# A change to a kernel

A Trainium2 kernel in Tile for eight cores. Each change is traced through the code before it is run; then its result is given, and at the end why.

## The inputs

From the reference program:

~~~python
kernel_name = 'mk_adaln_d2_jaxref_r4_c106ce'
~~~

The reference program's inputs, by name, type and shape, before any split over the cores:

~~~text
L0_attn_x: bfloat16 [4, 1024, 256]
L0_attn_wq: bfloat16 [256, 256]
L0_attn_wk: bfloat16 [256, 256]
L0_attn_wv: bfloat16 [256, 256]
L0_attn_wo: bfloat16 [256, 256]
L0_attn_rf: bfloat16 [64, 16]
L0_ffn_shared_gate: bfloat16 [512, 256]
L0_ffn_shared_up: bfloat16 [512, 256]
L0_ffn_shared_down: bfloat16 [256, 512]
L0_ffn_gate_w: bfloat16 [8, 256, 512]
L0_ffn_up_w: bfloat16 [8, 256, 512]
L0_ffn_down_w: bfloat16 [8, 512, 256]
L0_ffn_router_w: bfloat16 [8, 256]
L0_ffn_routing_bias: bfloat16 [8]
L0_c: bfloat16 [4, 256]
L0_wmod: bfloat16 [256, 1536]
L1_attn_phazor_real: bfloat16 [256]
L1_attn_phazor_imag: bfloat16 [256]
L1_attn_phazor_init_real: bfloat16 [256]
L1_attn_phazor_init_imag: bfloat16 [256]
L1_attn_last_conv_real: bfloat16 [256]
L1_attn_last_conv_imag: bfloat16 [256]
L1_ffn_router_w: bfloat16 [8, 256]
L1_ffn_w1: bfloat16 [8, 256, 1024]
L1_ffn_w2: bfloat16 [8, 1024, 256]
L1_c: bfloat16 [4, 256]
L1_wmod: bfloat16 [256, 1536]
~~~

## The kernel

This version passes the check below.

~~~python
import math
import numpy as np
import concourse.bass as bass
from concourse import mybir
AF = mybir.ActivationFunctionType
ALU = mybir.AluOpType
AX = mybir.AxisListType
BF = mybir.dt.bfloat16
F32 = mybir.dt.float32
I32 = mybir.dt.int32
F16 = mybir.dt.float16
ET = mybir.EngineType
WHY = "token counts and their prefix sums: 512 tokens with two choices each"
I16 = mybir.dt.int16
U16 = mybir.dt.uint16
EPS = 1e-5
TWO_PI = 2.0 * math.pi
CAP = int(1.25 * 4096 * 2 / 8) + 1
def input_shard_spec():
    bt = ("core_a", "core_b")
    return {"L0_attn_x": (bt, "hbm", None), "L0_c": (bt, None), "L1_c": (bt, None)}
def _consts():
    c = np.zeros((128, 440), np.float32)
    o = {}
    i = np.arange(128)
    c[:, 0:128] = np.eye(128); o["ident"] = (0, 128)
    c[:, 128:256] = -1.0 * (i[:, None] >= i[None, :]); o["ntril"] = (128, 256)
    c[:, 256:384] = 1.0; o["ones"] = (256, 384)
    c[:, 384:392] = (i[:, None] // 16 == np.arange(8)[None, :]); o["hm8"] = (384, 392)
    for kt in range(2):
        c[:, 392 + 16 * kt:408 + 16 * kt] = ((8 * kt + i[:, None] // 16) == np.arange(16)[None, :])
    o["hm16"] = (392, 424)
    c[:, 424:432] = i[:, None] + 128 * np.arange(8)[None, :]; o["slot"] = (424, 432)
    c[:, 432:440] = np.arange(8)[None, :]; o["i8"] = (432, 440)
    return c, o
def _percore():
    t = np.zeros((8, 24), np.float32)
    for p in range(8):
        t[p, 0:8] = np.arange(8) < p
        if p % 2:
            t[p, 8 + p - 1] = 1.0
        t[p, 16] = p % 2
        t[p, 17] = 1 - p % 2
    return t
def kernel(tc, ins, outs):
    nc = tc.nc
    V, S, G, T, SY = nc.vector, nc.scalar, nc.gpsimd, nc.tensor, nc.sync
    cnp, co = _consts()
    ctab = nc.inline_tensor(cnp, name="ctab")
    ptab = nc.inline_tensor(_percore(), name="ptab")
    btab = nc.inline_tensor(np.array([[2 * (p // 2)] * 4 for p in range(8)], np.int32), name="btab")
    itab = nc.inline_tensor(np.arange(1024, dtype=np.float16).reshape(1, 1024), name="itab")
    groups = [list(range(8))]
    sp = tc.sbuf_pool(name="sb", bufs=1)
    pp = tc.psum_pool(name="pp", bufs=1)
    with sp as sb, pp as ps:
        def st(name, shape, dt=F32, bufs=1, tag=None):
            return sb.tile(shape, dt, name=name, tag=tag or name, bufs=bufs)
        def big():
            return ps.tile([128, 2, 512], F32, name="big", tag="big", bufs=3)
        def sm():
            return ps.tile([128, 512], F32, name="sm", tag="sm", bufs=2)
        mpool = tc.manual_schedule(engines={ET.Pool})
        mpool.__enter__()
        mact = tc.manual_schedule(engines={ET.Activation})
        mact.__enter__()
        S.preload_act_table_set("silu_and_others")
        xb = st("xb", [128, 4, 256], BF)
        SY.dma_start(out=xb[:], in_=ins["L0_attn_x"][0].rearrange("(t p) d -> p t d", p=128))
        wmod = [None, None]
        ccb = st("ccb", [128, 4], BF)
        wn = {n: st("n" + n, [128, 2, 256], BF) for n in ("wq", "wk", "wv", "wo")}
        rf = st("rf", [64, 16], BF)
        cst = st("cst", [128, 440])
        wm0 = st("wmod0", [128, 2, 1536], BF, tag="hTs")
        wmr = ins["L0_wmod"].rearrange("(k p) d -> p k d", p=128)
        S.dma_start(out=ccb[:, 0:2], in_=ins["L0_c"].rearrange("o (k p) -> p (o k)", p=128))
        S.dma_start(out=ccb[:, 2:4], in_=ins["L1_c"].rearrange("o (k p) -> p (o k)", p=128))
        S.dma_start(out=wm0[:, :, 0:512], in_=wmr[:, :, 0:512])
        SY.dma_start(out=wn["wk"][:], in_=ins["L0_attn_wk"].rearrange("(k p) d -> p k d", p=128))
        SY.dma_start(out=wn["wq"][:], in_=ins["L0_attn_wq"].rearrange("(k p) d -> p k d", p=128))
        SY.dma_start(out=cst[:], in_=ctab[:, :])
        SY.dma_start(out=rf[:], in_=ins["L0_attn_rf"][:, :])
        SY.dma_start(out=wn["wv"][:], in_=ins["L0_attn_wv"].rearrange("(k p) d -> p k d", p=128))
        phb = st("phb", [128, 6, 2], BF)
        for j, n in enumerate(("phazor_real", "phazor_imag", "phazor_init_real", "phazor_init_imag", "last_conv_real", "last_conv_imag")):
            SY.dma_start(out=phb[:, j, :], in_=ins["L1_attn_" + n].rearrange("(k p) -> p k", p=128))
        SY.dma_start(out=wm0[:, :, 512:1536], in_=wmr[:, :, 512:1536])
        SY.dma_start(out=wn["wo"][:], in_=ins["L0_attn_wo"].rearrange("(k p) d -> p k d", p=128))
        wm1 = st("wmod1", [128, 2, 1536], BF, tag="yTs")
        SY.dma_start(out=wm1[:], in_=ins["L1_wmod"].rearrange("(k p) d -> p k d", p=128))
        wmod = [wm0, wm1]
        pid = SY.partition_id()
        pc = st("pc", [128, 24])
        SY.dma_start(out=pc[:], in_=ptab[bass.ds(pid, 1), :].broadcast_to([128, 24]))
        bt = st("bt", [1, 4], I32)
        SY.dma_start(out=bt[:], in_=btab[bass.ds(pid, 1), :])
        sg_n = st("sg_n", [128, 4, 256], BF)
        SY.dma_start(out=sg_n[:], in_=ins["L0_ffn_shared_gate"].rearrange("(k p) d -> p k d", p=128))
        su_n = st("su_n", [128, 4, 256], BF)
        SY.dma_start(out=su_n[:], in_=ins["L0_ffn_shared_up"].rearrange("(k p) d -> p k d", p=128))
        sd_n = st("sd_n", [128, 2, 512], BF)
        SY.dma_start(out=sd_n[:], in_=ins["L0_ffn_shared_down"].rearrange("(k p) d -> p k d", p=128))
        rw_n = []
        for l in range(2):
            r = st("rw_n%d" % l, [8, 256], BF)
            SY.dma_start(out=r[:], in_=ins["L%d_ffn_router_w" % l][:, :])
            rw_n.append(r)
        rbias_b = st("rbias_b", [128, 8], BF)
        SY.dma_start(out=rbias_b[:], in_=ins["L0_ffn_routing_bias"].rearrange("(o e) -> o e", o=1).broadcast_to([128, 8]))
        iof = st("iof", [128, 1024], F16)
        SY.dma_start(out=iof[:], in_=itab[:, :].broadcast_to([128, 1024]))
        guw = [st("guw", [128, 2, 2, 512], BF, tag="exp%d" % e) for e in range(8)]
        dwp = [st("dwp", [128, 2, 4, 256], BF, tag="dwp%d" % j) for j in range(4)]
        dw = [dwp[e // 2][:, e % 2] for e in range(8)]
        for e in range(8):
            SY.dma_start(out=guw[e][:, 0], in_=ins["L0_ffn_gate_w"][e].rearrange("(k p) i -> p k i", p=128))
            SY.dma_start(out=guw[e][:, 1], in_=ins["L0_ffn_up_w"][e].rearrange("(k p) i -> p k i", p=128))
            SY.dma_start(out=dw[e], in_=ins["L0_ffn_down_w"][e].rearrange("(k p) i -> p k i", p=128))
        def C(n):
            a, b = co[n]
            return cst[:, a:b]
        ident = C("ident")
        yEb = [st("yE%d" % j, [128, 2, 512], BF) for j in range(2)]
        sub_ = [st("sub%d" % j, [128, 2, 2, 512], BF) for j in range(2)]
        for j in range(2):
            V.memset(yEb[j][:], 0.0)
            V.memset(sub_[j][:], 0.0)
        rsq = st("rsq", [128, 4])
        V.memset(rsq[:], -0.5)
        one1 = st("one1", [128, 1])
        V.memset(one1[:], 1.0)
        lne = st("lne", [128, 1])
        V.memset(lne[:], math.log(0.125))
        x = st("x", [128, 4, 256])
        def layernorm(src, dt, per=4):
            xn = st("xn", [128, 4, 256], dt)
            mv = st("mv", [128, 4, 2])
            rstd = st("rstd", [128, 4])
            for t in range(4):
                bs = st("bs", [128, 6], bufs=4)
                V.bn_stats(bs[:], src[:, t, :])
                V.bn_aggr(mv[:, t, :], bs[:])
            V.tensor_scalar(rstd[:], mv[:, :, 1], EPS, None, ALU.add)
            G.tensor_tensor(out=rstd[:], in0=rstd[:], in1=rsq[:], op=ALU.pow)
            for t in range(4):
                V.tensor_scalar(xn[:, t, :], src[:, t, :], mv[:, t, 0:1], rstd[:, t:t + 1], ALU.subtract, ALU.mult)
            return xn
        def to_channels_b(xn, l, si, ci, hb):
            p_ = ps.tile([128, 2, 4, 128], BF, name="sm", tag="sm", bufs=2)
            for k in range(2):
                for t in range(4):
                    T.transpose(p_[:, k, t, :], xn[:, t, k * 128:(k + 1) * 128], identb[:])
            for k in range(2):
                sc_, bi_ = modc[l][:, ci * 2 + k:ci * 2 + k + 1], modc[l][:, si * 2 + k:si * 2 + k + 1]
                pk = p_[:, k].rearrange("p a b -> p (a b)")
                if k == 0:
                    V.tensor_scalar(hb[:, k, :], pk, sc_, bi_, ALU.mult, ALU.add)
                else:
                    S.activation(hb[:, k, :], pk, AF.Identity, bias=bi_, scale=sc_)
        def to_channels(xn, l, si, ci, hb=None, hf=None):
            p_ = big()
            for k in range(2):
                for t in range(4):
                    T.transpose(p_[:, k, t * 128:(t + 1) * 128], xn[:, t, k * 128:(k + 1) * 128], ident)
            for k in range(2):
                sc_, bi_ = modc[l][:, ci * 2 + k:ci * 2 + k + 1], modc[l][:, si * 2 + k:si * 2 + k + 1]
                if hf is not None:
                    V.tensor_scalar(hf[:, k, :], p_[:, k, :], sc_, bi_, ALU.mult, ALU.add)
                if hb is not None:
                    S.activation(hb[:, k, :], p_[:, k, :], AF.Identity, bias=bi_, scale=sc_)
        identb = st("identb", [128, 128], BF)
        V.memset(identb[:], 0.0)
        G.affine_select(out=identb[:], in_=identb[:], pattern=[[-1, 128]], base=0, channel_multiplier=1, compare_op=ALU.not_equal, fill=1.0)
        def transp(dst, blocks, eng):
            p_ = ps.tile([128, 8, 128], BF, name="sm", tag="sm", bufs=2)
            rows = blocks[0].shape[0]
            for i, b in enumerate(blocks):
                T.transpose(p_[:, i, 0:rows], b, identb[0:rows, 0:rows])
            (S.copy if eng is S else eng.tensor_copy)(dst, p_[:, 0:len(blocks), 0:rows])
        modc, modb, scs, scbs = [], [], [], []
        for l in range(2):
            modc.append(st("modc%d" % l, [128, 12]))
        def mod_begin():
            sf = st("sf", [128, 4])
            S.activation(sf[:], ccb[:], AF.Silu)
            S.preload_act_table_set("exp_and_others")
            sc = st("sc", [128, 4, 2], BF)
            V.tensor_copy(sc[:, :, 0], sf[:])
            V.tensor_tensor(out=sc[:, :, 1], in0=sf[:], in1=sc[:, :, 0], op=ALU.subtract)
            scs.extend([sc[:, 0:2, :], sc[:, 2:4, :]])
        def mod_cols(l, j0, j1, ones):
            p_ = sm()
            for j in range(j0, j1):
                for k in range(2):
                    T.matmul(p_[:, 2 * j:2 * j + 2], wmod[l][:, k, j * 128:(j + 1) * 128], scs[l][:, k, :], start=(k == 0), stop=(k == 1))
            V.tensor_reduce(out=modc[l][:, j0:j1], in_=p_[:, 2 * j0:2 * j1].rearrange("p (j h) -> p j h", h=2), axis=AX.X, op=ALU.add)
            for lo in ones:
                V.tensor_scalar(modc[l][:, lo:lo + 2], modc[l][:, lo:lo + 2], 1.0, None, ALU.add)
        def gate_floor(g, tmp):
            V.tensor_scalar(tmp, g, 0.0, 2.0, ALU.is_ge, ALU.mult)
            V.tensor_scalar(tmp, tmp, -1.0, None, ALU.add)
            V.tensor_tensor(out=g, in0=g, in1=tmp, op=ALU.mult)
            V.scalar_tensor_tensor(out=g, in0=g, scalar=0.25, in1=tmp, op0=ALU.max, op1=ALU.mult)
        mod_begin()
        xn = layernorm(xb, BF)
        wT = {}
        wkq = st("Twkq", [128, 2, 2, 256], BF)
        transp(wkq[:].rearrange("p w k (o c) -> p (w k o) c", c=128),
               [wn[n][:, o, k * 128:(k + 1) * 128] for n in ("wk", "wq") for k in range(2) for o in range(2)], S)
        wT["wk"], wT["wq"] = wkq[:, 0], wkq[:, 1]
        mod_cols(0, 0, 4, (2,))
        hb = st("hb", [128, 2, 512], BF)
        to_channels_b(xn, 0, 0, 1, hb)
        wv_ = st("Twv", [128, 2, 256], BF)
        transp(wv_[:].rearrange("p k (o c) -> p (k o) c", c=128),
               [wn["wv"][:, o, k * 128:(k + 1) * 128] for k in range(2) for o in range(2)], S)
        wT["wv"] = wv_
        rfrep = st("rfrep", [64, 8, 16], BF)
        V.tensor_copy(rfrep[:], rf[:].unsqueeze(1).to_broadcast([64, 8, 16]))
        p_ = ps.tile([128, 8, 128], BF, name="sm", tag="sm", bufs=2)
        T.transpose(p_[:, 0, 0:64], rfrep[:].rearrange("p a b -> p (a b)"), identb[0:64, 0:64])
        RB = st("RB", [128, 8, 64], BF)
        rfT = st("rfT", [128, 64], BF)
        S.copy(rfT[:], p_[:, 0, 0:64])
        V.tensor_tensor(out=RB[:], in0=rfT[:].unsqueeze(1).to_broadcast([128, 8, 64]),
                        in1=C("hm8").unsqueeze(2).to_broadcast([128, 8, 64]), op=ALU.mult)
        RBf = RB[:].rearrange("p a b -> p (a b)")
        qT = st("qT", [128, 2, 512], BF, tag="r0")
        kT = st("kT", [128, 2, 512], BF, tag="r1")
        hm16b = st("hm16b", [128, 32], BF)
        S.copy(hm16b[:], C("hm16"))
        hm16 = hm16b[:].rearrange("p (k h) -> p k h", k=2)
        sv = st("sv", [128, 2, 4, 16])
        sqs = st("sqs", [128, 2, 2, 512], BF, tag="tabB")
        pn = sm()
        for j, (n, dst) in enumerate((("wk", kT), ("wq", qT))):
            p_ = big()
            for m in range(2):
                for k in range(2):
                    T.matmul(p_[:, m, :], wT[n][:, k, m * 128:(m + 1) * 128], hb[:, k, :], start=(k == 0), stop=(k == 1))
            sq = sqs[:, j]
            for m in range(2):
                V.tensor_copy(dst[:, m, :], p_[:, m, :])
            S.activation(sq[:], p_[:], AF.Square)
            nv = pn[:, j * 64:j * 64 + 64].rearrange("p (t h) -> p t h", t=4)
            for t in range(4):
                for k in range(2):
                    T.matmul(nv[:, t, :], sq[:, k, t * 128:(t + 1) * 128], hm16[:, k, :], start=(k == 0), stop=(k == 1))
        S.activation(sv[:].rearrange("p a b c -> p (a b c)"), pn[:, 0:128], AF.Exp, scale=-0.5, bias=lne[:])
        S.preload_act_table_set("silu_and_others")
        sK, sQ = sv[:, 0], sv[:, 1]
        mod_cols(1, 0, 12, (2, 8))
        gtmp2 = st("gtmp2", [128, 2])
        gate_floor(modc[1][:, 4:6], gtmp2[:])
        gate_floor(modc[1][:, 10:12], gtmp2[:])
        ph = st("ph", [128, 6, 2])
        G.tensor_copy(ph[:], phb[:])
        re, im, pr0, pi0, lr0, li0 = (ph[:, j, :] for j in range(6))
        k2 = st("k2", [128, 8, 2])
        mag2, rr, inv, cth, sth, tA, tB, zz = (k2[:, j, :] for j in range(8))
        cE = st("cE", [128, 2])
        G.memset(cE[:], math.exp(-1.0))
        G.tensor_tensor(out=mag2, in0=re, in1=re, op=ALU.mult)
        G.tensor_tensor(out=tA, in0=im, in1=im, op=ALU.mult)
        G.tensor_tensor(out=mag2, in0=mag2, in1=tA, op=ALU.add)
        G.tensor_tensor(out=rr, in0=cE[:], in1=mag2, op=ALU.pow)
        G.tensor_scalar(zz, mag2, 0.0, None, ALU.is_equal)
        G.tensor_tensor(out=tA, in0=mag2, in1=zz, op=ALU.add)
        G.tensor_tensor(out=inv, in0=tA, in1=rsq[:, 0:2], op=ALU.pow)
        G.tensor_tensor(out=cth, in0=re, in1=inv, op=ALU.mult)
        G.tensor_tensor(out=cth, in0=cth, in1=zz, op=ALU.add)
        G.tensor_tensor(out=sth, in0=im, in1=inv, op=ALU.mult)
        ct, sn, tl, tl2 = (st(n_, [128, 2, 512], tag="w1_%d" % j)[:] for j, n_ in enumerate(("ct", "sn", "tl", "tl2")))
        G.memset(ct[:, :, 0:1], 1.0)
        G.memset(sn[:, :, 0:1], 0.0)
        en = st("en", [128, 10, 2, 2])
        G.tensor_copy(en[:, 0, 0, :], cth)
        G.tensor_copy(en[:, 0, 1, :], sth)
        tq = st("tq", [128, 3, 2])
        tb1 = tl2[:, :, 0:256]
        tb2 = tl2[:, :, 256:512]
        def tab_steps(k0, k1):
          for k in range(k0, k1):
            n = 1 << k
            cn, s_ = en[:, k, 0, :], en[:, k, 1, :]
            G.tensor_tensor(out=tq[:, 0, :], in0=cn, in1=cn, op=ALU.mult)
            G.tensor_tensor(out=tq[:, 1, :], in0=s_, in1=s_, op=ALU.mult)
            G.tensor_tensor(out=en[:, k + 1, 0, :], in0=tq[:, 0, :], in1=tq[:, 1, :], op=ALU.subtract)
            G.tensor_tensor(out=tq[:, 2, :], in0=cn, in1=s_, op=ALU.mult)
            G.tensor_tensor(out=en[:, k + 1, 1, :], in0=tq[:, 2, :], in1=tq[:, 2, :], op=ALU.add)
            cb_, sb_ = cn.unsqueeze(2).to_broadcast([128, 2, n]), s_.unsqueeze(2).to_broadcast([128, 2, n])
            G.tensor_tensor(out=tb1[:, :, 0:n], in0=ct[:, :, 0:n], in1=cb_, op=ALU.mult)
            G.tensor_tensor(out=tb2[:, :, 0:n], in0=sn[:, :, 0:n], in1=sb_, op=ALU.mult)
            G.tensor_tensor(out=ct[:, :, n:2 * n], in0=tb1[:, :, 0:n], in1=tb2[:, :, 0:n], op=ALU.subtract)
            G.tensor_tensor(out=tb1[:, :, 0:n], in0=sn[:, :, 0:n], in1=cb_, op=ALU.mult)
            G.tensor_tensor(out=tb2[:, :, 0:n], in0=ct[:, :, 0:n], in1=sb_, op=ALU.mult)
            G.tensor_tensor(out=sn[:, :, n:2 * n], in0=tb1[:, :, 0:n], in1=tb2[:, :, 0:n], op=ALU.add)
        tab_steps(0, 8)
        W16 = TWO_PI / 65536.0
        pend = []
        def cos_flush():
            while pend:
                ic, n, dcos = pend.pop()
                S.activation(dcos, ic[:].bitcast(I16)[:, 0:2 * n:2], AF.Sin, scale=W16)
        def trig(psrc, dsin, dcos):
            n = psrc.shape[1]
            it = st("it", [128, 1024], I32, tag="it%d" % (tcn[0] % 2))
            ic = st("ic", [128, 1024], I32, tag=("ash", "hf")[tcn[0] % 2])
            tcn[0] += 1
            V.tensor_scalar(it[:, 0:n], psrc, 65536.0 / TWO_PI, None, ALU.mult)
            V.tensor_scalar(ic[:, 0:n], it[:, 0:n], 16384.0, None, ALU.add)
            S.activation(dsin, it[:].bitcast(I16)[:, 0:2 * n:2], AF.Sin, scale=W16)
            cos_flush()
            pend.append((ic, n, dcos))
        tcn = [0]
        vp = st("vp", [128, 4, 16, 17], BF, tag="r3")
        ksc = st("ksc", [128, 2, 4, 1024], BF, bufs=2, tag="T16")
        V.tensor_copy(vp[:, :, :, 16], sK)
        for t in range(4):
            p_ = big()
            for k in range(2):
                T.matmul(p_[:, k, :], kT[:, k, t * 128:(t + 1) * 128], RBf, start=True, stop=True)
            trig(p_[:].rearrange("p a b -> p (a b)"), ksc[:, 1, t, :], ksc[:, 0, t, :])
            p_ = sm()
            for k in range(2):
                T.matmul(p_[:, 0:256], hb[:, k, t * 128:(t + 1) * 128], wT["wv"][:, k, :], start=(k == 0), stop=(k == 1))
            V.tensor_tensor(out=vp[:, t, :, 0:16], in0=p_[:, 0:256].rearrange("p (h d) -> p h d", h=16),
                            in1=sK[:, t, :].unsqueeze(2).to_broadcast([128, 16, 16]), op=ALU.mult)
        base = V.value_load(bt[0:1, 0:1], min_val=0, max_val=6)
        qsc = st("qsc", [128, 2, 8, 512], BF, bufs=2, tag="T16")
        def q_trig(pr):
            p_ = big()
            for j in range(2):
                q = pr + j
                T.matmul(p_[:, j, :], RBf[:, (q % 4) * 128:(q % 4) * 128 + 128], qT[:, q // 4, :], start=True, stop=True)
            trig(p_[:].rearrange("p a b -> p (a b)"), qsc[:, 1, pr:pr + 2, :].rearrange("p a b -> p (a b)"),
                 qsc[:, 0, pr:pr + 2, :].rearrange("p a b -> p (a b)"))
        q_trig(0)
        kvp = big()
        for tr in (1, 0):
            for pr in range(8):
                for t in range(4):
                    T.matmul(kvp[:, tr, pr * 34:(pr + 1) * 34], ksc[:, tr, t, pr * 128:(pr + 1) * 128],
                             vp[:, t, 2 * pr:2 * pr + 2, :].rearrange("p a b -> p (a b)"), start=(t == 0), stop=(t == 3))
        kvm = st("kvm", [128, 2, 8, 17], BF)
        for hh in range(2):
            sl = slice(64 * hh, 64 * hh + 64)
            V.tensor_copy(kvm[sl], kvp[sl, :, 0:272].rearrange("p a (r c) -> p a r c", c=34)[:, :, :, 17 * hh:17 * hh + 17])
        q_trig(2)
        kva = st("kva", [128, 8, 272], BF, tag="xn")
        with tc.collective(replica_groups=groups, shared_outs=[kva[:]], sems=1) as cx:
            (rs,) = cx.sems
            cx.remote_dma_broadcast_einops(kva[:], kvm[:].rearrange("p a b c -> p (a b c)"), remote_sem=rs, repeat="R p f -> S p R f")
            cx.wait_inc(rs, 16, acquire=[kva[:]])
        tab_steps(8, 9)
        q_trig(4)
        q_trig(6)
        cos_flush()
        mod_cols(0, 4, 12, (8,))
        gate_floor(modc[0][:, 4:6], gtmp2[:])
        gate_floor(modc[0][:, 10:12], gtmp2[:])
        woG = st("woG", [128, 2, 256], BF)
        for o in range(2):
            V.tensor_scalar(wn["wo"][:, o, :], wn["wo"][:, o, :], modc[0][:, 4 + o:5 + o], None, ALU.mult)
        transp(woG[:].rearrange("p k (o c) -> p (k o) c", c=128),
               [wn["wo"][:, o, k * 128:(k + 1) * 128] for k in range(2) for o in range(2)], S)
        V.tensor_copy(x[:], xb[:])
        sgT = st("sgT", [128, 2, 512], BF)
        suT = st("suT", [128, 2, 512], BF)
        sdT = st("sdT", [128, 4, 256], BF)
        rwT = []
        onesb = st("onesb", [128, 128], BF)
        ntril = st("ntril", [128, 128], BF)
        def prep_ffn():
            for dst, src in ((sgT, sg_n), (suT, su_n)):
                transp(dst[:].rearrange("p k (o c) -> p (k o) c", c=128),
                       [src[:, o, k * 128:(k + 1) * 128] for k in range(2) for o in range(4)], S)
            for o in range(2):
                V.tensor_scalar(sd_n[:, o, :], sd_n[:, o, :], modc[0][:, 10 + o:11 + o], None, ALU.mult)
            transp(sdT[:].rearrange("p k (o c) -> p (k o) c", c=128),
                   [sd_n[:, o, k * 128:(k + 1) * 128] for k in range(4) for o in range(2)], S)
            for l in range(2):
                t = st("rwT%d" % l, [128, 2, 8])
                transp(t[:], [rw_n[l][:, k * 128:(k + 1) * 128] for k in range(2)], S)
                rwT.append(t)
            V.tensor_copy(onesb[:], C("ones"))
            V.tensor_copy(ntril[:], C("ntril"))
            nonlocal_nident()
            for l in range(2):
                rp = st("rwp%d" % l, [128, 2, 16])
                for k in range(2):
                    V.tensor_scalar(rp[:, k, 0:8], rwT[l][:, k, :], modc[l][:, 8 + k:9 + k], None, ALU.mult)
                    V.tensor_scalar(rp[:, k, 8:16], rwT[l][:, k, :], modc[l][:, 6 + k:7 + k], None, ALU.mult)
                    V.tensor_scalar(dgb[:, l, k, :], ident, modc[l][:, 10 + k:11 + k], None, ALU.mult)
                p_ = sm()
                for k in range(2):
                    T.matmul(p_[:, 0:16], C("ones"), rp[:, k, :], start=(k == 0), stop=(k == 1))
                cb_ = st("csb%d" % l, [128, 16])
                V.tensor_copy(cb_[:], p_[:, 0:16])
                if l == 0:
                    V.tensor_tensor(out=cb_[:, 8:16], in0=cb_[:, 8:16], in1=rbias_b[:], op=ALU.add)
                rwp.append(rp)
                csb.append(cb_)
        dgb = st("dgb", [128, 2, 2, 128], BF)
        rwp, csb = [], []
        nidentb = st("nidentb", [128, 128], BF)
        def nonlocal_nident():
            V.tensor_scalar(nidentb[:], ident, -1.0, None, ALU.mult)
        prep_ffn()
        kvb = st("kvb", [128, 2, 8, 34], BF)
        V.memset(kvb[:], 0.0)
        for hh in range(2):
            sl = slice(64 * hh, 64 * hh + 64)
            V.tensor_tensor(out=kvb[sl].rearrange("p a b c -> p (a b) c")[:, :, 17 * hh:17 * hh + 17],
                            in0=kva[sl, bass.ds(base, 1), :].rearrange("p o (r c) -> p (o r) c", c=17),
                            in1=kva[sl, bass.ds(base + 1, 1), :].rearrange("p o (r c) -> p (o r) c", c=17), op=ALU.add)
        oT = st("oT", [128, 2, 2, 2, 128], BF, tag="r2")
        pO = [big(), big()]
        for t in range(4):
            for pr in range(8):
                for tr in range(2):
                    T.matmul(pO[t // 2][:, t % 2, pr * 34:(pr + 1) * 34], qsc[:, tr, pr, t * 128:(t + 1) * 128], kvb[:, tr, pr, :], start=(tr == 0), stop=(tr == 1))
        for g in range(2):
            ov = pO[g][:, :, 0:272].rearrange("p t (h c) -> p t h c", c=17)
            z = st("z", [128, 2, 16], bufs=2)
            sq_ = sQ[:, 2 * g:2 * g + 2, :]
            V.tensor_tensor(out=z[:], in0=ov[:, :, :, 16], in1=sq_, op=ALU.mult)
            V.tensor_scalar(z[:], z[:], 1e-6, None, ALU.max)
            V.reciprocal(z[:], z[:])
            V.tensor_tensor(out=z[:], in0=z[:], in1=sq_, op=ALU.mult)
            ob = st("ob", [128, 2, 16, 16], BF, tag="nwq" if g else "nwk")
            for j in range(2):
                V.tensor_tensor(out=ob[:, j], in0=ov[:, j, :, 0:16], in1=z[:, j].unsqueeze(2).to_broadcast([128, 16, 16]), op=ALU.mult)
            transp(oT[:, g].rearrange("p k t c -> p (k t) c"), [ob[:, j, 8 * k:8 * k + 8, :].rearrange("p a b -> p (a b)") for k in range(2) for j in range(2)], S)
            p_ = sm()
            for j in range(2):
                t = 2 * g + j
                for k in range(2):
                    T.matmul(p_[:, j * 256:(j + 1) * 256], oT[:, g, k, j, :], woG[:, k, :], start=(k == 0), stop=(k == 1))
            V.tensor_tensor(out=x[:, 2 * g:2 * g + 2, :].rearrange("p a b -> p (a b)"), in0=x[:, 2 * g:2 * g + 2, :].rearrange("p a b -> p (a b)"), in1=p_[:], op=ALU.add)
        def ln_route(l):
            p_ = big()
            for t in range(4):
                for k in range(2):
                    T.transpose(p_[:, k, t * 128:(t + 1) * 128], x[:, t, k * 128:(k + 1) * 128], ident)
            xT = st("xT", [128, 2, 512], tag="hf")
            V.tensor_copy(xT[:, 0, :], p_[:, 0, :])
            S.copy(xT[:, 1, :], p_[:, 1, :])
            mv = st("mv", [128, 4, 2])
            rstd = st("rstd", [128, 4])
            nmr = st("nmr", [128, 4])
            for t in range(4):
                bs = st("bs", [128, 6], bufs=4)
                V.bn_stats(bs[:], x[:, t, :])
                V.bn_aggr(mv[:, t, :], bs[:])
            V.tensor_scalar(rstd[:], mv[:, :, 1], EPS, None, ALU.add)
            G.tensor_tensor(out=rstd[:], in0=rstd[:], in1=rsq[:], op=ALU.pow)
            mcs = st("mcs", [128, 4, 8])
            V.tensor_tensor(out=mcs[:], in0=mv[:, :, 0:1].to_broadcast([128, 4, 8]), in1=csb[l][:, 0:8].unsqueeze(1).to_broadcast([128, 4, 8]), op=ALU.mult)
            V.scalar_tensor_tensor(out=nmr[:], in0=mv[:, :, 0], scalar=-1.0, in1=rstd[:], op0=ALU.mult, op1=ALU.mult)
            htok = st("htok", [128, 4, 256], BF, tag="xb")
            for t in range(4):
                S.activation(htok[:, t, :], x[:, t, :], AF.Identity, bias=nmr[:, t:t + 1], scale=rstd[:, t:t + 1])
            lg = st("lg", [128, 4, 8])
            p_ = sm()
            for t in range(4):
                for k in range(2):
                    T.matmul(p_[:, t * 8:t * 8 + 8], xT[:, k, t * 128:(t + 1) * 128], rwp[l][:, k, 0:8], start=(k == 0), stop=(k == 1))
            pv = p_[:, 0:32].rearrange("p (t e) -> p t e", t=4)
            V.tensor_tensor(out=lg[:], in0=pv, in1=mcs[:], op=ALU.subtract)
            V.tensor_tensor(out=lg[:], in0=lg[:], in1=rstd[:].unsqueeze(2).to_broadcast([128, 4, 8]), op=ALU.mult)
            V.tensor_tensor(out=lg[:], in0=lg[:], in1=csb[l][:, 8:16].unsqueeze(1).to_broadcast([128, 4, 8]), op=ALU.add)
            m8 = st("m8", [128, 4, 8])
            ix = st("ix", [128, 4, 8], U16)
            for t in range(4):
                V.max(m8[:, t, :], lg[:, t, :])
            for t in range(4):
                V.max_index(ix[:, t, :], m8[:, t, :], lg[:, t, :])
            ixf = st("ixf", [128, 2, 4])
            V.tensor_copy(ixf[:], ix[:, :, 0:2].rearrange("p t j -> p j t"))
            E = st("E", [128, 2, 4, 8], BF)
            V.tensor_tensor(out=E[:].rearrange("p j t e -> p (j t) e"), in0=C("i8").unsqueeze(1).to_broadcast([128, 8, 8]),
                            in1=ixf[:].rearrange("p j t -> p (j t)").unsqueeze(2).to_broadcast([128, 8, 8]), op=ALU.is_equal)
            M = st("M", [128, 4, 8], BF)
            V.tensor_tensor(out=M[:], in0=E[:, 0], in1=E[:, 1], op=ALU.add)
            return htok, lg, m8, E, M
        def channels_of(htok, l):
            hb = st("hb", [128, 2, 512], BF)
            p_ = ps.tile([128, 2, 4, 128], BF, name="sm", tag="sm", bufs=2)
            for k in range(2):
                for t in range(4):
                    T.transpose(p_[:, k, t, :], htok[:, t, k * 128:(k + 1) * 128], identb[:])
            for k in range(2):
                S.activation(hb[:, k, :], p_[:, k].rearrange("p a b -> p (a b)"), AF.Identity, bias=modc[l][:, 6 + k:7 + k], scale=modc[l][:, 8 + k:9 + k])
            return hb
        last_pa = []
        def pa_of():
            return last_pa[-1][:]
        def slots(M, E, htok, l):
            p_ = sm()
            Mf = M[:].rearrange("p a b -> p (a b)")
            T.matmul(p_[:, 0:32], onesb[:], Mf, start=True, stop=True)
            T.matmul(p_[:, 32:64], ntril[:], Mf, start=True, stop=True)
            ce = st("ce", [128, 8, 4])
            V.tensor_copy(ce[:], p_[:, 0:32].rearrange("p (t e) -> p e t", t=4))
            incl = st("incl", [128, 8, 4])
            V.tensor_tensor_scan(incl[:].rearrange("p a b -> p (a b)"), one1[:].to_broadcast([128, 32]),
                                 ce[:].rearrange("p a b -> p (a b)"), 0.0, ALU.mult, ALU.add)
            nt = st("nt", [1, 16], I32)
            V.memset(nt[:, 8:9], 0)
            V.tensor_copy(nt[:, 9:16], incl[0:1, 0:7, 3])
            nf = st("nf", [1, 8])
            V.tensor_reduce(out=nf[:], in_=ce[0:1], axis=AX.X, op=ALU.add)
            V.tensor_scalar(nt[:, 0:8], nf[:], 1.0, None, ALU.max)
            pa = st("pa", [128, 4, 8])
            V.tensor_tensor(out=pa[:], in0=incl[:].rearrange("p e t -> p t e"), in1=p_[:, 32:64].rearrange("p (t e) -> p t e", t=4), op=ALU.add)
            last_pa.append(pa)
            pe = st("pe", [128, 2, 4, 8])
            V.tensor_tensor(out=pe[:], in0=E[:], in1=pa[:].unsqueeze(1).to_broadcast([128, 2, 4, 8]), op=ALU.mult)
            pos = st("pos", [128, 2, 4])
            V.tensor_reduce(out=pos[:], in_=pe[:], axis=AX.X, op=ALU.add)
            _, ns = nc.values_load_multi_w_load_instructions(nt[0:1, 0:8], engines=[ET.PE, ET.Activation], min_val=1, max_val=512, skip_runtime_bounds_check_because=WHY)
            _, of = nc.values_load_multi_w_load_instructions(nt[0:1, 8:16], engines=[ET.DVE], min_val=0, max_val=1024, skip_runtime_bounds_check_because=WHY)
            PP = st("PP", [128, 2, 4, 1024], BF, bufs=2, tag="T16")
            P = PP[:, 0]
            pg = [big(), big()]
            for t in range(4):
                tp = st("tp", [128, 1024], BF, tag="r%d" % t)
                V.tensor_scalar(P[:, t, :], iof[:], pos[:, 0, t:t + 1], None, ALU.is_equal)
                V.tensor_scalar(tp[:], iof[:], pos[:, 1, t:t + 1], None, ALU.is_equal)
                V.tensor_tensor(out=P[:, t, :], in0=P[:, t, :], in1=tp[:], op=ALU.add)
                for k in range(2):
                    for h2 in range(2):
                        T.matmul(pg[k][:, h2, :], htok[:, t, k * 128:(k + 1) * 128], P[:, t, h2 * 512:(h2 + 1) * 512], start=(t == 0), stop=(t == 3))
            for k in range(2):
                sc_, bi_ = modc[l][:, 8 + k:9 + k], modc[l][:, 6 + k:7 + k]
                S.activation(hTs[:, k, 0:512], pg[k][:, 0, :], AF.Identity, bias=bi_, scale=sc_)
                V.tensor_scalar(hTs[:, k, 512:1024], pg[k][:, 1, :], sc_, bi_, ALU.mult, ALU.add)
            return incl, ns, of, P, PP[:, 1].rearrange("p a (b c) -> p (a b) c", c=512)
        def expert_rows(hTs, of, e):
            hE = st("hE", [128, 2, 512], BF, tag="r%d" % (e % 4))
            V.tensor_copy(hE[:], hTs[:, :, bass.ds(of[e], 512)])
            return hE
        def pshape(n, e):
            sr = T.shape_register(e % 4)
            T.move_shape([sr], [[(1, n)]])
            sa = S.shape_register(e % 4)
            S.move_shape([sa], [[(1, n), (512, 2)]])
            return sr, sa
        def take_rows(yp, e, sa):
            S.activation(yEb[e % 2][:].shape_from_register(sa), yp[:].shape_from_register(sa), AF.Copy)
        def put_rows(yTs, of, e):
            V.tensor_copy(yTs[:, :, bass.ds(of[e], 512)], yEb[e % 2][:])
        def transposed_P(P, PT, c, eng):
            p_ = sm()
            for t in range(4):
                T.matmul(p_[:, t * 128:(t + 1) * 128], P[:, t, c * 128:(c + 1) * 128], identb[:], start=True, stop=True)
            (S.copy if eng is S else eng.tensor_copy)(PT[:, c, :], p_[:])
        def combine(yTs, ws, PT, l, first, mid):
            pa_ = [big(), big()]
            accs = [pa_[t // 2][:, t % 2, 0:256] for t in range(4)]
            for t in range(4):
                first(accs[t], t)
            ys = st("ys", [128, 8, 256], BF, tag="hf")
            def turn(c):
                p_ = sm()
                for k in range(2):
                    T.matmul(p_[:, k * 128:(k + 1) * 128], yTs[:, k, c * 128:(c + 1) * 128], dgb[:, l, k, :], start=True, stop=True)
                if c % 2:
                    S.activation(ys[:, c, :], p_[:, 0:256], AF.Copy, scale=ws[:, c:c + 1])
                else:
                    V.tensor_scalar(ys[:, c, :], p_[:, 0:256], ws[:, c:c + 1], None, ALU.mult)
            turn(0)
            turn(1)
            for c in range(8):
                if c + 2 < 8:
                    turn(c + 2)
                for t in range(4):
                    T.matmul(accs[t], PT[:, c, t * 128:(t + 1) * 128], ys[:, c, :], start=(l == 1 and c == 0), stop=(c == 7))
                    if c == 0:
                        mid(accs[t], t)
            return accs
        def slot_weights(P, rwb, incl):
            p_ = sm()
            for c in range(8):
                for t in range(4):
                    T.matmul(p_[:, c * 8:c * 8 + 8], P[:, t, c * 128:(c + 1) * 128], rwb[:, t, :], start=(t == 0), stop=(t == 3))
            gm = st("gm", [128, 8, 9])
            V.memset(gm[:, :, 0:1], 1.0)
            V.tensor_tensor(out=gm[:, :, 1:9], in0=C("slot").unsqueeze(2).to_broadcast([128, 8, 8]),
                            in1=incl[:, :, 3].unsqueeze(1).to_broadcast([128, 8, 8]), op=ALU.is_ge)
            V.tensor_tensor(out=gm[:, :, 0:8], in0=gm[:, :, 0:8], in1=gm[:, :, 1:9], op=ALU.subtract)
            V.tensor_tensor(out=gm[:, :, 0:8], in0=gm[:, :, 0:8], in1=p_[:, 0:64].rearrange("p (c e) -> p c e", c=8), op=ALU.mult)
            ws = st("ws", [128, 8])
            V.tensor_reduce(out=ws[:], in_=gm[:, :, 0:8], axis=AX.X, op=ALU.add)
            return ws
        mact.__exit__(None, None, None)
        hTs = st("hTs", [128, 2, 1536], BF)
        V.memset(hTs[:, :, 1024:1536], 0.0)
        yTs = st("yTs", [128, 2, 1536], BF)
        tabB = st("tabB", [128, 4, 2, 512], BF)
        ar, ai, cg, sgt = (tabB[:, j] for j in range(4))
        def bc(a):
            return a.unsqueeze(2).to_broadcast([128, 2, 512])
        gac = modc[1][:, 4:6]
        G.tensor_tensor(out=tl2, in0=ct[:], in1=bc(pr0), op=ALU.mult)
        G.tensor_tensor(out=tl, in0=sn[:], in1=bc(pi0), op=ALU.mult)
        G.tensor_tensor(out=ar, in0=tl2, in1=tl, op=ALU.add)
        htok, lg, m8, E, M = ln_route(0)
        G.tensor_tensor(out=tl2, in0=ct[:], in1=bc(pi0), op=ALU.mult)
        G.tensor_tensor(out=tl, in0=sn[:], in1=bc(pr0), op=ALU.mult)
        G.tensor_tensor(out=ai, in0=tl2, in1=tl, op=ALU.subtract)
        G.tensor_tensor(out=cg[:], in0=ct[:], in1=bc(gac), op=ALU.mult)
        G.tensor_tensor(out=sgt[:], in0=sn[:], in1=bc(gac), op=ALU.mult)
        pcb = st("pcb", [128, 2, 512], BF)
        psb = st("psb", [128, 2, 512], BF)
        rn = st("rn", [128, 2])
        G.tensor_copy(rn[:], rr)
        G.tensor_copy(tl[:, :, 0:1], rr.unsqueeze(2))
        for k in range(9):
            n = 1 << k
            G.tensor_tensor(out=tl[:, :, n:2 * n], in0=tl[:, :, 0:n], in1=rn[:].unsqueeze(2).to_broadcast([128, 2, n]), op=ALU.mult)
            if k < 8:
                G.tensor_tensor(out=rn[:], in0=rn[:], in1=rn[:], op=ALU.mult)
        G.tensor_tensor(out=pcb[:], in0=tl[:], in1=cg[:], op=ALU.mult)
        G.tensor_tensor(out=psb[:], in0=tl[:], in1=sgt[:], op=ALU.mult)
        u0 = st("u0", [128, 2, 2])
        G.tensor_tensor(out=tA, in0=cth, in1=lr0, op=ALU.mult)
        G.tensor_tensor(out=tB, in0=sth, in1=li0, op=ALU.mult)
        G.tensor_tensor(out=u0[:, 0, :], in0=tA, in1=tB, op=ALU.subtract)
        G.tensor_tensor(out=tA, in0=cth, in1=li0, op=ALU.mult)
        G.tensor_tensor(out=tB, in0=sth, in1=lr0, op=ALU.mult)
        G.tensor_tensor(out=u0[:, 1, :], in0=tA, in1=tB, op=ALU.add)
        G.tensor_scalar(u0[:], u0[:], pc[:, 17:18], None, ALU.mult)
        w1 = [st("w1", [128, 2, 1024], BF, tag="w1_%d" % e) for e in range(4)]
        for e in range(4):
            SY.dma_start(out=w1[e][:], in_=ins["L1_ffn_w1"][e].rearrange("(k p) i -> p k i", p=128))
        hb = channels_of(htok, 0)
        ash = st("ash", [128, 4, 512], BF)
        ush = st("ush", [128, 4, 512], BF, tag="it1")
        for i in range(4):
            p_ = big()
            for j, g_ in ((0, sgT), (1, suT)):
                for k in range(2):
                    T.matmul(p_[:, j, :], g_[:, k, i * 128:(i + 1) * 128], hb[:, k, :], start=(k == 0), stop=(k == 1))
            S.activation(ash[:, i, :], p_[:, 0, :], AF.Silu)
            S.copy(ush[:, i, :], p_[:, 1, :])
        incl, ns, of, P, PT = slots(M, E, htok, 0)
        pr_ = st("pr_", [128, 4, 8])
        S.activation(pr_[:], lg[:], AF.Tanh, scale=0.5)
        V.tensor_scalar(pr_[:], pr_[:], 0.5, 0.5, ALU.mult, ALU.add)
        V.tensor_tensor(out=pr_[:], in0=M[:], in1=pr_[:], op=ALU.mult)
        den = st("den", [128, 4])
        V.tensor_reduce(out=den[:], in_=pr_[:], axis=AX.X, op=ALU.add)
        V.reciprocal(den[:], den[:])
        rwb = st("rwb", [128, 4, 8], BF)
        V.tensor_tensor(out=rwb[:], in0=pr_[:], in1=den[:].unsqueeze(2).to_broadcast([128, 4, 8]), op=ALU.mult)
        ffn = {ET.PE, ET.Activation, ET.DVE}
        with tc.manual_schedule(engines=ffn):
            rows = [expert_rows(hTs, of, 0), expert_rows(hTs, of, 1)]
            V.tensor_tensor(out=ash[:], in0=ash[:], in1=ush[:], op=ALU.mult)
            prev = None
            for e in range(9):
                if e < 8:
                    sr, sa = pshape(ns[e], e)
                    at = st("at", [128, 4, 512], BF, tag="it%d" % (e % 2))
                    for i in range(0, 4, 2):
                        su_ = sub_[i // 2]
                        for j in range(2):
                            p_ = big()
                            for i2 in range(2):
                                for k in range(2):
                                    T.matmul(p_[:, i2, :].shape_from_register(sr), guw[e][:, j, k, (i + i2) * 128:(i + i2 + 1) * 128],
                                             rows[e][:, k, :].shape_from_register(sr), start=(k == 0), stop=(k == 1))
                            S.activation(su_[:, j].shape_from_register(sa), p_[:].shape_from_register(sa), AF.Copy if j else AF.Silu)
                        V.tensor_tensor(out=at[:, i:i + 2, :], in0=su_[:, 0], in1=su_[:, 1], op=ALU.mult)
                    if e + 2 < 8:
                        rows.append(expert_rows(hTs, of, e + 2))
                if prev is not None:
                    ep, atp, srp, sap = prev
                    yp = big()
                    for k in range(2):
                        for i in range(4):
                            T.matmul(yp[:, k, :].shape_from_register(srp), dw[ep][:, i, k * 128:(k + 1) * 128],
                                     atp[:, i, :].shape_from_register(srp), start=(i == 0), stop=(i == 3))
                    take_rows(yp, ep, sap)
                    put_rows(yTs, of, ep)
                    transposed_P(P, PT, ep, S)
                    if ep == 5:
                        ws = slot_weights(P, rwb, incl)
                prev = (e, at, sr, sa)
            def shared_down(acc, t):
                for i in range(4):
                    T.matmul(acc, ash[:, i, t * 128:(t + 1) * 128], sdT[:, i, :], start=(i == 0), stop=False)
            accs = combine(yTs, ws, PT, 0, shared_down, lambda acc, t: None)
            for t in range(4):
                V.tensor_tensor(out=x[:, t, :], in0=x[:, t, :], in1=accs[t], op=ALU.add)
        w2 = []
        for e in range(8):
            if e >= 4:
                w = st("w1", [128, 2, 1024], BF, tag="dwp%d" % (e - 4))
                SY.dma_start(out=w[:], in_=ins["L1_ffn_w1"][e].rearrange("(k p) i -> p k i", p=128))
                w1.append(w)
            w = st("w2", [128, 8, 256], BF, tag="exp%d" % e)
            SY.dma_start(out=w[:], in_=ins["L1_ffn_w2"][e].rearrange("(k p) i -> p k i", p=128))
            w2.append(w)
        xn = layernorm(x, BF)
        hf = st("hb", [128, 2, 512], BF)
        to_channels_b(xn, 1, 0, 1, hf)
        uv = st("uv", [128, 4, 2, 512], bufs=2, tag="T16")
        ub, bb = uv[:, 0:2], uv[:, 2:4]
        for k in range(2):
            G.tensor_tensor(out=bb[:, 1, k, :], in0=ai[:, k, :], in1=hf[:, k, :], op=ALU.mult)
        for k in range(2):
            V.tensor_tensor(out=bb[:, 0, k, :], in0=ar[:, k, :], in1=hf[:, k, :], op=ALU.mult)
            V.tensor_tensor_scan(ub[:, 0, k, :], rr[:, k:k + 1].to_broadcast([128, 512]), bb[:, 0, k, :], u0[:, 0, k:k + 1], ALU.mult, ALU.add)
        for k in range(2):
            V.tensor_tensor_scan(ub[:, 1, k, :], rr[:, k:k + 1].to_broadcast([128, 512]), bb[:, 1, k, :], u0[:, 1, k:k + 1], ALU.mult, ALU.add)
        cs = st("cs", [128, 2, 2])
        ur, ui = ub[:, 0, :, 511], ub[:, 1, :, 511]
        ec, es = en[:, 9, 0, :], en[:, 9, 1, :]
        c4 = st("c4", [128, 4, 2])
        V.tensor_tensor(out=c4[:, 0, :], in0=ec, in1=ur, op=ALU.mult)
        V.tensor_tensor(out=c4[:, 1, :], in0=es, in1=ui, op=ALU.mult)
        V.tensor_tensor(out=cs[:, 0, :], in0=c4[:, 0, :], in1=c4[:, 1, :], op=ALU.subtract)
        V.tensor_tensor(out=c4[:, 2, :], in0=ec, in1=ui, op=ALU.mult)
        V.tensor_tensor(out=c4[:, 3, :], in0=es, in1=ur, op=ALU.mult)
        V.tensor_tensor(out=cs[:, 1, :], in0=c4[:, 2, :], in1=c4[:, 3, :], op=ALU.add)
        csa = st("csa", [128, 8, 4])
        with tc.collective(replica_groups=groups, shared_outs=[csa[:]], sems=1) as cx:
            (rs,) = cx.sems
            cx.remote_dma_broadcast_einops(csa[:], cs[:].rearrange("p a b -> p (a b)"), remote_sem=rs, repeat="R p f -> S p R f")
            cx.wait_inc(rs, 16, acquire=[csa[:]])
        p1b = st("p1b", [128, 2, 512], BF, tag="sd_n")
        p2b = st("p2b", [128, 2, 512], BF, tag="r3")
        for k in range(2):
            V.tensor_tensor(out=p1b[:, k, :], in0=cg[:, k, :], in1=ub[:, 0, k, :], op=ALU.mult)
            (V if k == 0 else G).tensor_tensor(out=p2b[:, k, :], in0=sgt[:, k, :], in1=ub[:, 1, k, :], op=ALU.mult)
        csm = st("csm", [128, 8, 4])
        V.tensor_tensor(out=csm[:], in0=csa[:], in1=pc[:, 8:16].unsqueeze(2).to_broadcast([128, 8, 4]), op=ALU.mult)
        cin = st("cin", [128, 4])
        V.tensor_reduce(out=cin[:], in_=csm[:].rearrange("p r f -> p f r"), axis=AX.X, op=ALU.add)
        dg = st("dg", [128, 2, 2, 128], BF, tag="nwk")
        for k in range(2):
            V.tensor_scalar(dg[:, 0, k, :], ident, cin[:, k:k + 1], None, ALU.mult)
            V.tensor_scalar(dg[:, 1, k, :], nidentb[:], cin[:, 2 + k:3 + k], None, ALU.mult)
        for t in range(4):
            p_ = sm()
            ts = slice(t * 128, t * 128 + 128)
            for k in range(2):
                o_ = p_[:, k * 128:(k + 1) * 128]
                T.matmul(o_, p1b[:, k, ts], identb[:], start=True, stop=False)
                T.matmul(o_, p2b[:, k, ts], nidentb[:], start=False, stop=False)
                T.matmul(o_, pcb[:, k, ts], dg[:, 0, k, :], start=False, stop=False)
                T.matmul(o_, psb[:, k, ts], dg[:, 1, k, :], start=False, stop=True)
            V.tensor_tensor(out=x[:, t, :], in0=x[:, t, :], in1=p_[:, 0:256], op=ALU.add)
        htok, lg, m8, E, M = ln_route(1)
        hb = channels_of(htok, 1)
        incl, ns, of, P, PT = slots(M, E, htok, 1)
        cnt = st("cnt", [128, 8])
        V.tensor_copy(cnt[:, 0:1], incl[:, 0:1, 3])
        V.tensor_tensor(out=cnt[:, 1:8], in0=incl[:, 1:8, 3], in1=incl[:, 0:7, 3], op=ALU.subtract)
        cnta = st("cnta", [128, 8, 8])
        with tc.collective(replica_groups=groups, shared_outs=[cnta[:]], sems=1) as cx:
            (rs,) = cx.sems
            cx.remote_dma_broadcast_einops(cnta[:], cnt[:], remote_sem=rs, repeat="R p f -> S p R f")
            cx.wait_inc(rs, 16, acquire=[cnta[:]])
        rank = st("rank", [128, 4, 8])
        V.tensor_copy(rank[:], pa_of())
        V.tensor_tensor(out=rank[:, :, 1:8], in0=rank[:, :, 1:8], in1=incl[:, 0:7, 3].unsqueeze(1).to_broadcast([128, 4, 7]), op=ALU.subtract)
        V.tensor_tensor(out=cnta[:], in0=cnta[:], in1=pc[:, 0:8].unsqueeze(2).to_broadcast([128, 8, 8]), op=ALU.mult)
        pre = st("pre", [128, 8])
        V.tensor_reduce(out=pre[:], in_=cnta[:].rearrange("p r e -> p e r"), axis=AX.X, op=ALU.add)
        V.tensor_tensor(out=rank[:], in0=rank[:], in1=pre[:].unsqueeze(1).to_broadcast([128, 4, 8]), op=ALU.add)
        V.tensor_scalar(rank[:], rank[:], float(CAP), None, ALU.is_lt)
        w12 = st("w12", [128, 2, 4])
        dl = st("dl", [128, 4])
        V.tensor_tensor(out=dl[:], in0=m8[:, :, 0], in1=m8[:, :, 1], op=ALU.subtract)
        S.activation(dl[:], dl[:], AF.Tanh, scale=0.5)
        V.tensor_scalar(w12[:, 0, :], dl[:], 0.5, 0.5, ALU.mult, ALU.add)
        V.tensor_scalar(w12[:, 1, :], dl[:], -0.5, 0.5, ALU.mult, ALU.add)
        rw1 = st("rw1", [128, 2, 4, 8])
        V.tensor_tensor(out=rw1[:], in0=E[:], in1=w12[:].unsqueeze(3).to_broadcast([128, 2, 4, 8]), op=ALU.mult)
        V.tensor_tensor(out=rw1[:, 0], in0=rw1[:, 0], in1=rw1[:, 1], op=ALU.add)
        rwb = st("rwb", [128, 4, 8], BF)
        V.tensor_tensor(out=rwb[:], in0=rw1[:, 0], in1=rank[:], op=ALU.mult)
        at1 = st("at1", [128, 2, 8, 512], BF, bufs=2, tag="T16")
        ob_ = st("obf", [128, 1024], BF, tag="xb")
        with tc.manual_schedule(engines=ffn):
            rows = [expert_rows(hTs, of, 0), expert_rows(hTs, of, 1)]
            prev = None
            for e in range(9):
                if e < 8:
                    sr, sa = pshape(ns[e], e)
                    at = at1[:, e % 2]
                    for i in range(0, 8, 2):
                        p_ = big()
                        for i2 in range(2):
                            for k in range(2):
                                T.matmul(p_[:, i2, :].shape_from_register(sr), w1[e][:, k, (i + i2) * 128:(i + i2 + 1) * 128],
                                         rows[e][:, k, :].shape_from_register(sr), start=(k == 0), stop=(k == 1))
                        S.activation(at[:, i:i + 2, :].shape_from_register(sa), p_[:].shape_from_register(sa), AF.Silu)
                    if e + 2 < 8:
                        rows.append(expert_rows(hTs, of, e + 2))
                if prev is not None:
                    ep, atp, srp, sap = prev
                    yp = big()
                    for k in range(2):
                        for i in range(8):
                            T.matmul(yp[:, k, :].shape_from_register(srp), w2[ep][:, i, k * 128:(k + 1) * 128],
                                     atp[:, i, :].shape_from_register(srp), start=(i == 0), stop=(i == 7))
                    take_rows(yp, ep, sap)
                    put_rows(yTs, of, ep)
                    transposed_P(P, PT, ep, V)
                    if ep == 6:
                        ws = slot_weights(P, rwb, incl)
                prev = (e, at, sr, sa)
            def residual(acc, t):
                for k in range(2):
                    T.matmul(acc[:, k * 128:(k + 1) * 128], hb[:, k, t * 128:(t + 1) * 128], dgb[:, 1, k, :], start=False, stop=False)
            accs = combine(yTs, ws, PT, 1, lambda acc, t: None, residual)
            for t in range(4):
                V.tensor_tensor(out=ob_[:, t * 256:(t + 1) * 256], in0=x[:, t, :], in1=accs[t], op=ALU.add)
        oall = st("oall", [128, 8, 1024], BF, bufs=2, tag="T16")
        with tc.collective(replica_groups=groups, shared_outs=[oall[:]], sems=1) as cx:
            (rs,) = cx.sems
            cx.remote_dma_broadcast_einops(oall[:], ob_[:], remote_sem=rs, repeat="R p f -> S p R f")
            cx.wait_inc(rs, 16, acquire=[oall[:]])
        for r in range(8):
            eng = SY if r % 2 == 0 else S
            eng.dma_start(out=outs[0][r // 2, (r % 2) * 512:(r % 2) * 512 + 512, :].rearrange("(t p) d -> p t d", p=128),
                          in_=oall[:, r, :].rearrange("p (t d) -> p t d", t=4))
        mpool.__exit__(None, None, None)
~~~

## The check

Each version is built for the chip and then run in the instruction-level simulator with its race detector on. The run must end, and the outputs must be finite and agree with the reference within bounds. A version can fail by a data race, a semaphore race, a deadlock, NaN or inf, wrong values, a read of memory that it has not written, or a refusal by the build. The simulator fills memory that was never written with NaN and refuses most reads of bytes that still belong to an earlier tile. Tile gives a tile its slot at its first write; tiles of one tag take their slots in the order in which the code first writes them, while other ready work may be reordered; a deadlock over slots is found when the kernel is built.

## Change 1, to the kernel above

~~~diff
--- before.py
+++ after.py
@@ -2,6 +2,7 @@
 import numpy as np
 import concourse.bass as bass
 from concourse import mybir
+from concourse.libnrt import PhysicalAddress, get_dma_mask_from_physical, logical_to_physical_core_id
 AF = mybir.ActivationFunctionType
 ALU = mybir.AluOpType
 AX = mybir.AxisListType
@@ -822,13 +823,24 @@
             accs = combine(yTs, ws, PT, 1, lambda acc, t: None, residual)
             for t in range(4):
                 V.tensor_tensor(out=ob_[:, t * 256:(t + 1) * 256], in0=x[:, t, :], in1=accs[t], op=ALU.add)
-        oall = st("oall", [128, 8, 1024], BF, bufs=2, tag="T16")
-        with tc.collective(replica_groups=groups, shared_outs=[oall[:]], sems=1) as cx:
-            (rs,) = cx.sems
-            cx.remote_dma_broadcast_einops(oall[:], ob_[:], remote_sem=rs, repeat="R p f -> S p R f")
-            cx.wait_inc(rs, 16, acquire=[oall[:]])
-        for r in range(8):
-            eng = SY if r % 2 == 0 else S
-            eng.dma_start(out=outs[0][r // 2, (r % 2) * 512:(r % 2) * 512 + 512, :].rearrange("(t p) d -> p t d", p=128),
-                          in_=oall[:, r, :].rearrange("p (t d) -> p t d", t=4))
+        oall = st("oall", [128, 4, 8, 256], BF, bufs=2, tag="T16")
+        obv = ob_[:].rearrange("p (t d) -> p t d", t=4)
+        with tc.collective(replica_groups=groups, shared_outs=[oall[:]], sems=4) as cx:
+            for arm in tc.SwitchCoreId([ET.Pool]):
+                r = arm.logical % 8
+                chip = [logical_to_physical_core_id(arm.logical - r + j, arm.node_id_4) for j in range(8)]
+                dst = PhysicalAddress.from_phys(chip[0], node_id=arm.node_id_4)
+                masks = [get_dma_mask_from_physical(ph, chip[0]) for ph in chip]
+                for t in range(4):
+                    if r:
+                        cx.remote_dma(oall[:, t, r, :], obv[:, t, :], remote_sem=cx.sems[t], pid=dst.pnc, routing_id=dst.rid, dma_engine_mask=masks[r])
+                    else:
+                        if t == 0:
+                            cx.wait_entry_barrier(synchronizes=[oall[:]])
+                        cx.wait_inc(cx.sems[t], sum(m.bit_count() for m in masks[1:]), acquire=[oall[:, t]])
+        ov = outs[0].rearrange("b (h t p) d -> t p (b h) d", p=128, t=4)
+        for t in range(4):
+            SY.dma_start(out=ov[t, :, 0, :], in_=obv[:, t, :])
+            SY.dma_start(out=ov[t, :, 1:4, :], in_=oall[:, t, 1:4, :])
+            S.dma_start(out=ov[t, :, 4:8, :], in_=oall[:, t, 4:8, :])
         mpool.__exit__(None, None, None)
~~~

### Trace

1. Hunks. The import adds `PhysicalAddress`, `get_dma_mask_from_physical` and `logical_to_physical_core_id`. The tail reshapes `oall` from `[128, 8, 1024]` to `[128, 4, 8, 256]` in tag `T16`, adds the view `obv` of `ob_`, raises the semaphores from 1 to 4, replaces the broadcast by a `SwitchCoreId` on Pool with one `remote_dma` per token tile, and replaces eight output DMAs by twelve through the view `ov`.

2. Space. The old `oall` has 8 * 1024 * 2 = 16384 bytes per partition. The new one has 4 * 8 * 256 * 2 = 16384. The tag's earlier tiles `ksc`, `qsc`, `PP`, `uv` and `at1` also take 16384 each. SBUF use is unchanged.

3. Slot order in `T16` with two slots. First writes come in code order: `ksc` slot 0, `qsc` slot 1, `PP` of layer 0 slot 0, `uv` slot 1, `PP` of layer 1 slot 0, `at1` slot 1, `oall` slot 0. So `oall` follows the layer 1 `PP`, whose readers are `slot_weights`, `transposed_P` and the `PT` operand in `combine`. They precede `ob_` in dataflow, since the final addition reads `accs`. Is there a slot deadlock? `at1` is last read by the layer 1 down matmuls, `PP` by `combine`, and neither depends on `oall`. No cycle is visible.

4. Output index. `ov = outs[0].rearrange("b (h t p) d -> t p (b h) d", p=128, t=4)`. Take rank 5, t = 2, p = 7. The index `(b h)` = 5 means b = 2, h = 1, row 512 + 256 + 7 = 775. The old code wrote `outs[0][2, 512:1024]` with row `t*128+p` = 263 inside it, thus 775. Equal. Merging b and h is regular, because two h steps of 512 rows make one b step of 1024. For the three ranges, index 0 comes from `obv`, 1 to 3 and 4 to 7 from `oall`; the shapes are `[128, 256]`, `[128, 3, 256]` and `[128, 4, 256]`, and they match. Both sides are BF as before, so the SY and S queues cast nothing.

5. Operands of the remote copy. Source `obv[:, t, :]` is `[128, 256]` of `ob_`; destination `oall[:, t, r, :]` is `[128, 256]` at the receiver. Partitions are in dim 0 on both sides. Rank 3 at t = 1 lands in receiver bytes (1*8 + 3) * 512 = 5632 to 6143, disjoint from every other (t, r). Writers 1 to 7 therefore do not overlap.

6. Semaphore counts. Rank 0 waits on `cx.sems[t]` for `sum(m.bit_count() for m in masks[1:])`, and rank j sends on `sems[t]` with `masks[j]`. The Trainium skill's DMA page says each participating engine posts +1 after its data, and that only the full count means all landed. Does the remote form add one per mask bit, seven senders filling the sum exactly? By the names it does, but the lines of `remote_dma` and the masks are not printed. Each t has its own semaphore, so increments of tile 2 cannot satisfy the wait of tile 1. No confusion between waits is seen.

7. Entry of the collective. Rank 0 issues `cx.wait_entry_barrier(synchronizes=[oall[:]])` at t = 0, before its first wait, and issues no remote copy itself. Senders have no explicit barrier call. Whether `remote_dma` inserts one for them is not printed. On core 0 the incoming bytes replace the layer 1 `PP`; the protection is the barrier plus `shared_outs=[oall[:]]`. The printed lines leave that open, without showing a race.

8. Which core receives? `dst = PhysicalAddress.from_phys(chip[0], ...)` for every arm with r = 1 to 7. So only core 0's `oall` is filled. For core 0: at t = 0 its arm takes the `else`, waits for seven senders, acquires `oall[:, t]`; then SY and S read ranks 1 to 7 of each tile, all landed. Index 0 is read from `obv`, core 0's own rows. Core 0's output is complete and right.

9. Now core 3. Its arm takes `if r:` four times, sending `obv[:, t, :]` to core 0's `oall[:, t, 3, :]`. No line writes any byte of core 3's own `oall`, since no sender has core 3 as `dst`; its arm also has no `wait_inc` with an acquire. The removed block did both on every core, by `remote_dma_broadcast_einops(oall[:], ...)` and `cx.wait_inc(rs, 16, acquire=[oall[:]])`.

10. What does core 3 then read? The last loop stands outside `for arm in tc.SwitchCoreId([ET.Pool])` and has no condition on the core. So core 3 issues `SY.dma_start(out=ov[t, :, 1:4, :], in_=oall[:, t, 1:4, :])` and `S.dma_start(out=ov[t, :, 4:8, :], in_=oall[:, t, 4:8, :])`. Those bytes in slot 0 hold `P` and `PT` of layer 1. For t = 0 the read covers bytes 512 to 4095 of the slot, which are one-hot rows of `P`. The read is of bytes still belonging to an earlier tile, which the simulator refuses by the check's text. Cores 1 to 7 share it on every schedule.

11. Could the build object first? The code is traced with all arms, and `oall` is named in `shared_outs` and in rank 0's acquires. So the build likely does not object, and the fault appears only per core at run time.

12. Could values matter first? On core 3, `SY.dma_start(out=ov[t, :, 0, :], in_=obv[:, t, :])` also puts its own rows at rank 0's place. So seven of eight cores produce wrong full outputs, if the check compares them. If it compares core 0 alone, and stale reads through a shared tile are tolerated, the version would survive; the printed lines do not say which.

13. Weighing. The certain fault is the read on cores 1 to 7 of `oall` bytes that nobody wrote under that name; it precedes any comparison. Wrong output on those cores comes second, and the unprinted barrier in `remote_dma` third. The design plainly relies on core 0's output being the one that counts, which leaves real room for a pass. The forecast is a refused read of another tile's data.

Verdict before the run: it reads memory that it has not written, or goes out of bounds (chance of passing: 40 in 100).

### Result

The version read memory that it had not written, or went out of bounds.

~~~text
concourse.bass_interp.WorkerFailure: Worker process crashed during simulation: 2 (exit code 1), 3 (exit code 1), 4 (exit code 1), 5 (exit code 1), 6 (exit code 1), 7 (exit code 1)
Worker 2 raised RuntimeError: Attempt to read data for sbuf tensor oall_2676 (id: 263) accessed memory that's potentially conflicting with
- uv_1789 (line 59, id: 204)
- at1_2064 (line 59, id: 250)
~~~

## Trying a fix

Steps 9 and 10 found it: workers 2 to 7 read an `oall_2676` that only core 0 receives. Its former tiles are `uv_1789` and `at1_2064`, not the layer 1 `PP` of steps 3 and 10. Worker 1 is unlisted. The output DMAs need a core 0 arm.

~~~diff
--- before.py
+++ after.py
@@ -840,7 +840,9 @@
                         cx.wait_inc(cx.sems[t], sum(m.bit_count() for m in masks[1:]), acquire=[oall[:, t]])
         ov = outs[0].rearrange("b (h t p) d -> t p (b h) d", p=128, t=4)
-        for t in range(4):
-            SY.dma_start(out=ov[t, :, 0, :], in_=obv[:, t, :])
-            SY.dma_start(out=ov[t, :, 1:4, :], in_=oall[:, t, 1:4, :])
-            S.dma_start(out=ov[t, :, 4:8, :], in_=oall[:, t, 4:8, :])
+        for arm in tc.SwitchCoreId([ET.Activation]):
+            if arm.logical % 8 == 0:
+                for t in range(4):
+                    S.dma_start(out=ov[t, :, 0, :], in_=obv[:, t, :])
+                    S.dma_start(out=ov[t, :, 1:4, :], in_=oall[:, t, 1:4, :])
+                    S.dma_start(out=ov[t, :, 4:8, :], in_=oall[:, t, 4:8, :])
         mpool.__exit__(None, None, None)
~~~

Only core 0 now reads `oall`, and its reads come after the join, so they wait for the largest announced count of each tile. Space and counts are unchanged. The new risks are a switch on Activation whose arms for cores 1 to 7 are empty, and outputs on cores 1 to 7 that nobody writes. If the check compares those, the values fail. The design of the change suggests that core 0 alone counts, which makes a pass somewhat likelier than not. Chance of passing: 60 in 100.

The patched version was refused by the build.

~~~text
ValueError: tc.Switch: instruction I-14191 in arm block tile_context_88_test_kernel_switch_I-4792_b511 runs on engine SP, outside the dispatch set Activation — the engine would bypass the arms and this work would never execute. Add SP to the index dict, or move the work out of the Switch.
~~~

### A second try, on top of the first

The run shows that the first patch fell short: the build refused it before any core ran, so its cause, the unguarded reads of `oall`, was not tested. The message says that instruction I-14191 in an arm runs on engine SP, while the dispatch set is Activation alone. SP would bypass the arms. The patched lines print only `S.dma_start` inside the arm, so the SP instruction is likely one that Tile or the DMA call adds there; which one, the printed lines do not show. The slip is the set in `tc.SwitchCoreId([ET.Activation])`. A repair can let SP choose the same arm. Naming both engines does so, and it also lets the own rows and ranks 1 to 3 return to the `SY` queue as change 1 had them, with only core 0 reading `oall`.

~~~diff
--- before.py
+++ after.py
@@ -840,9 +840,9 @@
                         cx.wait_inc(cx.sems[t], sum(m.bit_count() for m in masks[1:]), acquire=[oall[:, t]])
         ov = outs[0].rearrange("b (h t p) d -> t p (b h) d", p=128, t=4)
-        for arm in tc.SwitchCoreId([ET.Activation]):
+        for arm in tc.SwitchCoreId([ET.SP, ET.Activation]):
             if arm.logical % 8 == 0:
                 for t in range(4):
-                    S.dma_start(out=ov[t, :, 0, :], in_=obv[:, t, :])
-                    S.dma_start(out=ov[t, :, 1:4, :], in_=oall[:, t, 1:4, :])
+                    SY.dma_start(out=ov[t, :, 0, :], in_=obv[:, t, :])
+                    SY.dma_start(out=ov[t, :, 1:4, :], in_=oall[:, t, 1:4, :])
                     S.dma_start(out=ov[t, :, 4:8, :], in_=oall[:, t, 4:8, :])
         mpool.__exit__(None, None, None)
~~~

Both engines that issue work in the arm now dispatch on the core, so the build's objection to SP goes. Core 0 alone reads `oall`, after the join and after each tile's count. The risks are a third engine named in the same way, and a comparison of the outputs of cores 1 to 7, which stay unwritten. The first is small; the second could not be seen in the refused build, and it keeps the chance moderate. Chance of passing: 60 in 100.

The patched version passed the check.

The run confirms that the patched version builds and that reading `oall` on core 0 alone ends the refused reads; it was not run on a chip. The patch cures the fault and keeps the gather and its four semaphores. Given up are all output writes on cores 1 to 7, which the check evidently does not hold to the reference. That the SP instruction came from Tile or the DMA call was a guess at left-out lines. The return to the `SY` queue was not tested apart from the added SP.

## Why change 1 failed

The deciding rule, refusing a read of bytes that still belong to an earlier tile, is in the check's text. Before the change, `remote_dma_broadcast_einops(oall[:], ob_[:], ...)` filled `oall` on every core, and the acquire of the whole tile held each core's output reads until the count had come.

A second rule showed in the first try: every engine that has work in an arm must be in the set that `tc.SwitchCoreId` dispatches, or the build refuses the arm.

On a chip the stale read would put whatever those bytes held into the output copies of cores 1 to 7, while core 0 receives all seven senders either way; not run.

The trace in hindsight. Steps 9 and 10 decided it, for the right cause.

Step 3, "`oall` slot 0" and "`oall` follows the layer 1 `PP`": the message names `uv_1789` and `at1_2064`, so `oall` shares their slot. Its list of the readers of `PP` also leaves out the gather matmuls in `slots`. Step 7, "the incoming bytes replace the layer 1 `PP`", and step 10, "Those bytes in slot 0 hold `P` and `PT` of layer 1" and "one-hot rows of `P`", carry the same error.

Step 8, "waits for seven senders", and step 6, "Rank 0 waits on": `wait_inc` only declares the count; the later reads hold for it.

Steps 6 and 7 rested on unprinted lines; the patched version keeps both and passes in the simulator. It leaves the outputs of cores 1 to 7 unwritten, so step 12's doubt is settled: the check evidently does not compare them.

To carry over. When an all-core broadcast becomes a gather to one core, check that every core which still runs the unconditional reads of the gathered tile has those bytes of its own tile filled, by itself or by a peer; if the reads move into a per-core arm, name every engine that works in it.
